# A change to a kernel

A Trainium2 kernel in raw Bass. Each change is traced through the code before it is run; then its result is given, and at the end why.

## The inputs

The reference program's inputs, by name, type and shape:

~~~text
L0_attn_x: float32 [16, 256, 128]
L0_attn_W_in: float32 [128, 512]
L0_attn_conv_w: float32 [4, 1, 256]
L0_attn_conv_b: float32 [256]
L0_attn_W_x: float32 [256, 96]
L0_attn_W_dt: float32 [64, 256]
L0_attn_b_dt: float32 [256]
L0_attn_A_log: float32 [256, 16]
L0_attn_D: float32 [256]
L0_attn_W_out: float32 [256, 128]
L0_ffn_gate_w: float32 [128, 64]
L0_ffn_gate_b: float32 [64]
L0_ffn_w1: float32 [64, 128, 512]
L0_ffn_b1: float32 [64, 512]
L0_ffn_w2: float32 [64, 512, 128]
L0_ffn_b2: float32 [64, 128]
~~~

## The kernel

This version passes the check below. Parts that the changes do not touch are left out, as marked.

~~~python
import concourse.bass as bass
from concourse import mybir
from contextlib import ExitStack
FP = mybir.dt.float32
BF = mybir.dt.bfloat16
I32 = mybir.dt.int32
U32 = mybir.dt.uint32
ALU = mybir.AluOpType
ACT = mybir.ActivationFunctionType
P = 128
T = 4096
D = 128
NI = T // P
E = 64
CAP = 64
H = 512
HC = H // P
# ... lines 18 to 21 left out
BS, SEQ = 16, 256
C2 = 2
NS = 16
DTR = 64
KC = 4
CH = 512
NQ = T // CH
# ... lines 29 to 32 left out
NCG = C2 * P // CW
# ... lines 34 to 60 left out
                  hT=PAIRS, y_psum=PAIRS, yo=PAIRS, gdiag=K * NI // 4 * 3, sum=8, x=8, x4=K * 8)
def macaron(nc, x_in, W_in, conv_w, conv_b, W_x, W_dt, b_dt, A_log, D_w, W_out,
            gate_w, gate_b, w1, b1, w2, b2, out):
    ctx = ExitStack()
    with ctx:
        def sb(name, shape, dt=FP):
            return ctx.enter_context(nc.sbuf_tensor(name, shape, dt))
        xn_dram = [nc.dram_tensor(f"xn_dram{f}", [T, D], FP).ap() for f in range(2)]
        y_dram = [nc.dram_tensor(f"y_dram{f}", [K * T, D], FP).ap() for f in range(2)]
        c_dram = nc.dram_tensor("c_dram", [NQ, CC, NS, CH], FP).ap()
        dt_dram = nc.dram_tensor("dt_dram", [NQ, SLOTS, C2 * P, CH], FP).ap()
        b2_dram = nc.dram_tensor("b2_dram", [3, E, D], BF).ap()
        X = sb("X", [P, NI, D])
        R1 = sb("R1", [P, 4096])
        R2 = sb("R2", [P, 4096])
        BIG = sb("BIG", [P, 32768])
        ident = sb("ident", [P, P])
        zeros = sb("zeros", [P, 128])
        gw = sb("gw", [P, E])
# ... lines 80 to 86 stand in the diff
        Wdt = sb("Wdt", [DTR + 1, C2 * P])
        Wout = sb("Wout", [P, C2, D])
        An4 = sb("An4", [P, NCG, GS])
        fold64 = sb("fold64", [P, 64])
        fold32 = sb("fold32", [P, CW])
        state_more = sb("state_more", [P, 2, C2 * CH])
        stack = sb("stack", [P, T], BF)
        st = sb("st", [P, NI, 6])
        mv = sb("mv", [P, NI, 2])
        rstd = sb("rstd", [P, NI])
        nmr = sb("nmr", [P, NI])
        gate = sb("gate", [P, NI, K])
        gsum = sb("gsum", [P, NI])
        low = sb("low", [P, K, NI], BF)
        high = sb("high", [P, 1])
        earlier = sb("earlier", [P, P], BF)
        ones = sb("ones", [P, P], BF)
        one = sb("one", [1, P])
        ixb = sb("ixb", [P, K, NI], BF)
        ci = sb("ci", [P, PAIRS], I32)
        si = sb("si", [P, PAIRS], I32)
        gtmp = sb("gtmp", [P, 1])
        tok_idx = sb("tok_idx", [P, PAIRS], I32)
        row_idx = sb("row_idx", [P, PAIRS], I32)
# ... lines 111 to 115 left out
        b2_rows = small[0:E, 1440:1440 + D]
        b2_parts = small[0:E, 1568:1568 + 3 * D // 2].bitcast(BF).rearrange("e (w d) -> e w d", w=3)
        b2_rest = small[0:E, 1760:1760 + D]
        code_sb = small[:, 1152:1152 + CAP]
        rf = small[:, 1280:1280 + 5 * PAIRS].rearrange("p (m j) -> p m j", m=5)
        XN = R1[:, :].rearrange("p (i d) -> p i d", d=D)
        XT = R2[:, :]
        wbuf = [BIG[:, 2048 * s:2048 * s + 2048] for s in range(RING)]
        wbuf += [R1[:, 2048:4096], state_more[:, :, :].rearrange("p u n -> p (u n)")]
        w1s = [w[:, 0:1024].rearrange("p (a h) -> p a h", a=2) for w in wbuf]
        w2s = [w[:, 1024:2048].rearrange("p (a c d) -> p a c d", a=2, c=HC) for w in wbuf]
        B0 = 2048 * RING
        V = R2[:, 0:3072].bitcast(BF).rearrange("p (k e i) -> p k e i", k=K, i=NI)
        mask = R2[:, 3072:3328].bitcast(BF).rearrange("p (e q) -> p e q", q=NQ)
        running = R2[:, 3328:3840].rearrange("p (e q) -> p e q", q=NQ)
        marks = BIG[:, B0:B0 + 1024].bitcast(BF).rearrange("p (e i) -> p e i", i=NI)
        prefix = BIG[:, B0 + 1024:B0 + 2048].bitcast(BF).rearrange("p (e i) -> p e i", i=NI)
        W = BIG[:, B0 + 2048:B0 + 8192].bitcast(BF)\
# ... lines 134 to 139 stand in the diff
        hb = [BIG[:, B1 + 1024 + 512 * u:B1 + 1536 + 512 * u] for u in range(2)]
        hT = [BIG[:, B1 + 2048 + 512 * u:B1 + 2560 + 512 * u].rearrange("p (c n) -> p c n", c=HC)
              for u in range(2)]
        xt = [BIG[:, B1 + 3072 + 128 * u:B1 + 3200 + 128 * u] for u in range(2)]
        yo = [BIG[:, B1 + 3328 + 128 * s:B1 + 3456 + 128 * s] for s in range(RING)]
        b2s = [BIG[0:3, B1 + 4352 + 128 * s:B1 + 4480 + 128 * s].bitcast(BF).rearrange("w (a d) -> w a d", a=2)
               for s in range(RING)]
        B2 = B1 + 4352 + 128 * RING
        iotaE = BIG[:, B2:B2 + 1024].bitcast(BF).rearrange("p (e i) -> p e i", i=NI)
        place = [BIG[:, c:c + 1024].bitcast(BF).rearrange("p (n i) -> p n i", i=NI)
                 for c in (B0, B0 + 1024, B1 + 3072)]
        assert B2 + 1024 <= 32768
        xg = [R1[:, 128 * s:128 * s + 128] for s in range(RING)]
        gdiag = [R2[:, :], BIG[:, B0:B0 + 4096], BIG[:, B0 + 4096:B0 + 8192]]
        YK = BIG[:, 0:K * 4096].rearrange("p (k i d) -> p k i d", k=K, d=D)
        dA = BIG[:, 0:6144].rearrange("p (u b g t) -> p u b g t", u=6, b=2, g=2)
        state = [BIG[:, 6144 + 1024 * u:7168 + 1024 * u] for u in range(3)]
        prod = [BIG[:, 9216 + 1024 * u:10240 + 1024 * u].rearrange("p (b g t) -> p b g t", b=2, g=2) for u in range(RP)]
        dB = [BIG[:, 16384 + 4096 * u:20480 + 4096 * u].rearrange("p (k n s) -> p k n s", k=4, n=NS) for u in range(2)]
        HH = [BIG[:, 24576 + 1024 * u:25600 + 1024 * u].rearrange("p (h t) -> p h t", h=C2) for u in range(3)]
        SG = [BIG[:, 27648 + 1024 * u:28672 + 1024 * u].rearrange("p (h t) -> p h t", h=C2) for u in range(2)]
        dtR = [w.rearrange("p (b t) -> p b t", b=2) for w in
               [BIG[:, 29696 + 512 * u:30208 + 512 * u] for u in range(6)] + [R1[:, 512 * u:512 * u + 512] for u in range(2)]]
        XTp = [R1[:, 1024 + 520 * u:1024 + 520 * u + 2 * 259].rearrange("p (b t) -> p b t", b=2) for u in range(2)]
# ... lines 164 to 167 left out
        DT, DTU = [state_more[:, u, :].rearrange("p (h t) -> p h t", h=C2) for u in range(2)]
        dT = [small[:, 1024 * u:1024 * u + 1024].rearrange("p (k c) -> p k c", k=4) for u in range(2)]
        ps = ctx.enter_context(nc.psum_tensor("ps", [P, 8, 512], FP))
        L = ps[:, 0:4, :].rearrange("p g (k e) -> p (g k) e", e=E)
        G = Sems(ctx, nc, "g")
        M = Sems(ctx, nc, "m")
# ... lines 174 to 180 left out
        def ln_vector(e, S, before_stats=None):
# ... lines 182 to 197 left out
            step(nc.vector.tensor_scalar(v, mv[:, :, 1], EPS, None, ALU.add))
            step(nc.vector.tensor_single_scalar(z.bitcast(I32), v.bitcast(I32), 1, ALU.arith_shift_right))
            step(nc.vector.tensor_scalar(rstd[:, :].bitcast(I32), z.bitcast(I32), -1.0, float(0x5F3759DF),
                                         ALU.mult, ALU.add))
            for k in range(3):
                step(nc.vector.tensor_tensor(y, rstd[:, :], rstd[:, :], ALU.mult))
                step(nc.vector.scalar_tensor_tensor(out=z, in0=y, scalar=-0.5, in1=v, op0=ALU.mult, op1=ALU.mult))
                step(nc.vector.scalar_tensor_tensor(out=rstd[:, :], in0=z, scalar=1.5, in1=rstd[:, :],
                                                    op0=ALU.add, op1=ALU.mult))
            step(nc.vector.scalar_tensor_tensor(out=nmr[:, :], in0=mv[:, :, 0], scalar=-1.0, in1=rstd[:, :],
                                                op0=ALU.mult, op1=ALU.mult))
        def ln_normalise(e, S):
            for i in range(NI):
                if i % 4 < 3:
                    nc.vector.tensor_scalar(XN[:, i, :], X[:, i, :], mv[:, i, 0:1], rstd[:, i:i + 1],
                                            ALU.subtract, ALU.mult).then_inc(S("normed"), 1)
        def ln_scalar(e, S, ST):
            e.wait_ge(*ST.at("rstd", STAT_TOTALS["rstd"]))
            for i in range(3, NI, 4):
                nc.scalar.activation(XN[:, i, :], X[:, i, :], ACT.Identity, bias=nmr[:, i:i + 1],
                                     scale=rstd[:, i:i + 1]).then_inc(S("normed_act"), 1)
# ... lines 219 to 226 left out
        def ln_copy(e, S, g):
            e.wait_ge(*S.at("transposed", g + 1))
            src = ps[:, 4 + g % 4, :].rearrange("d (k p) -> d k p", k=4)
            dst = XT.rearrange("d (i p) -> d i p", i=NI)[:, 4 * g:4 * g + 4, :]
# ... lines 231 to 238 left out
        def moe_sync(e, S, f):
# ... lines 240 to 272 left out
            if f == 0:
                for k in range(K):
                    e.dma_start(y_dram[0][k * T:(k + 1) * T, :].rearrange("(p i) d -> p i d", p=P),
                                zeros[:, :].unsqueeze(1).broadcast_to([P, 32, 128])).then_inc(S("zeroed"), 16)
# ... lines 277 to 286 left out
        def moe_scalar(e, S, LS, f):
# ... lines 288 to 292 left out
            for k in range(K):
                e.wait_ge(*S.at("V", k + 1))
                nc.scalar.activation(W[:, k, 0], V[:, k], ACT.Copy, scale=high[:, 0:1]).then_inc(S("WH"), 1)
# ... lines 296 to 308 left out
            def gate_diagonals(j, s, r):
                if s % 4 == 3:
                    return
                for k in range(K):
                    nc.scalar.activation(gdiag[k][:, bass.ds(P * j, P)], ident[:, :], ACT.Copy,
                                         scale=gate[:, bass.ds(j, 1), k]).then_inc(S("gdiag"), 1)
# ... lines 315 to 332 left out
        def moe_tensor(e, S, LS, f):
            def logits(g):
                e.wait_ge(*LS.at("xT", 2 * g + 2))
                for k in range(8):
                    i = 8 * g + k
                    last = nc.tensor.matmul(ps[:, g, E * k:E * k + E], XT[:, i * P:i * P + P], gw[:, :],
# ... lines 339 to 342 left out
            else:
                e.wait_ge(M("x"), NQ)
            for g in range(4):
                nc.tensor.matmul(ps[:, g, :], one[:, :], gb[:, :].unsqueeze(1).broadcast_to([1, 8, E]),
# ... lines 347 to 437 left out
        def moe_vector(e, S, LS, f, before_stats=None):
# ... lines 439 to 449 left out
            nc.vector.tensor_tensor(gate[:, :, :], m8[:, :, 0:K], m8[:, :, 0:1].broadcast_to([P, NI, K]),
# ... lines 451 to 453 left out
            for k in range(K):
                nc.vector.tensor_tensor(V[:, k], iotaE, ixb[:, k, :].unsqueeze(1).broadcast_to([P, E, NI]),
                                        ALU.is_equal).then_inc(S("V"), 1)
            for k in range(1, K):
# ... lines 458 to 460 left out
                nc.vector.tensor_tensor(marks, V[:, 0] if k == 1 else marks, V[:, k], ALU.add)\
                    .then_inc(S("marks"), 1)
            nc.vector.tensor_tensor(W[:, 0, 1], V[:, 0], low[:, 0, :].unsqueeze(1).broadcast_to([P, E, NI]),
                                    ALU.mult).then_inc(S("WL"), 1)
            e.wait_ge(*S.at("before", 1))
            e.wait_ge(*S.at("mask", 2))
            nc.vector.tensor_tensor_scan(running.rearrange("p e q -> p (e q)"), mask.rearrange("p e q -> p (e q)"),
                                         ps[:, 7, :], 0.0, ALU.mult, ALU.add).then_inc(S("running"), 1)
# ... lines 469 to 471 left out
            nc.vector.tensor_tensor(prefix_j[:, 0], ps[:, 4, :].rearrange("p (e q) -> p e q", q=NQ), running,
                                    ALU.add).then_inc(S("prefix"), 1)
            for j in range(1, 4):
                e.wait_ge(*S.at("prefix", j))
                nc.vector.tensor_tensor(prefix_j[:, j], prefix_j[:, j - 1], marks_j[:, j - 1], ALU.add)\
                    .then_inc(S("prefix"), 1)
            e.wait_ge(*S.at("prefix", 4))
            nc.vector.tensor_tensor(picked, V, prefix.unsqueeze(1).broadcast_to([P, K, E, NI]), ALU.mult)\
                .then_inc(S("picked"), 1)
            half = E // 2
            for n in range(6):
                e.wait_ge(*S.at("picked", n + 1))
                nc.vector.tensor_tensor(picked[:, :, 0:half], picked[:, :, 0:half], picked[:, :, half:2 * half],
                                        ALU.add).then_inc(S("picked"), 1)
                half //= 2
            e.wait_ge(*S.at("picked", 7))
            for k in range(K):
                nc.vector.tensor_tensor(place[k], iotaE, picked[:, k, 0:1, :].broadcast_to([P, CAP, NI]),
# ... lines 490 to 495 left out
            nc.vector.scalar_tensor_tensor(out=gate[:, :, :], in0=gate[:, :, :], scalar=0.5,
                                           in1=gsum[:, :].unsqueeze(2).broadcast_to([P, NI, K]),
                                           op0=ALU.mult, op1=ALU.mult).then_inc(S("gs"), 1)
# ... lines 499 to 505 left out
            base, tok, k32, row, empty = [rf[:, m, :] for m in range(5)]
# ... lines 507 to 511 left out
            nc.vector.tensor_scalar(base, high_part, float(NI), float(-NI), ALU.mult, ALU.add).then_inc(S("decode"), 1)
            e.wait_ge(*S.at("decode", 3))
            nc.vector.tensor_tensor(tok, base, si[:, :], ALU.add).then_inc(S("decode"), 1)
# ... lines 515 to 517 left out
            nc.vector.tensor_scalar(empty, high_part, 0.0, float(2 * K * T), ALU.is_equal, ALU.mult)\
                .then_inc(S("decode"), 1)
            e.wait_ge(*S.at("decode", 5))
            nc.vector.scalar_tensor_tensor(out=row, in0=k32, scalar=float(T // NI), in1=tok,
                                           op0=ALU.mult, op1=ALU.add).then_inc(S("decode"), 1)
            e.wait_ge(*S.at("decode", 8))
            nc.vector.tensor_tensor(row_idx[:, :], row, empty, ALU.add).then_inc(S("decode"), 1)
# ... lines 525 to 531 left out
            def bias1(j, s, r):
# ... lines 533 to 535 left out
                bias = b1T[:, bass.ds(2 * HC * j, 2 * HC)].unsqueeze(2).broadcast_to([P, 2 * HC, CAP])
                nc.vector.tensor_tensor(hb[s % 2].rearrange("p (c n) -> p c n", n=CAP),
                                        ps[:, 3 + s % 2, :].rearrange("p (c n) -> p c n", n=CAP), bias,
                                        ALU.add).then_inc(S("hb"), 1)
# ... lines 540 to 548 left out
        def moe_residual(e, S, f, g):
            i = 4 * g + 3
            e.wait_ge(G(f"yk{PIECE[g]}"), 16 * K * (f + 1))
            for k in range(K):
                if k:
                    e.wait_ge(*S.at("x4", K * g + k))
                nc.vector.scalar_tensor_tensor(out=X[:, i, :], in0=YK[:, k, i, :], scalar=gate[:, i, k:k + 1],
                                               in1=X[:, i, :], op0=ALU.mult, op1=ALU.add).then_inc(S("x4"), 1)
                if k == 0:
                    e.wait_ge(*S.at("sum", g + 1))
                    t = X[:, 4 * g:4 * g + 3, :].rearrange("p i d -> p (i d)")
                    nc.vector.tensor_tensor(t, t, ps[:, g, 0:3 * D], ALU.add).then_inc(S("x"), 1)
# ... lines 561 to 568 left out
        def moe_pool(e, S, LS, f):
# ... lines 570 to 576 left out
            for k in range(1, K):
                e.wait_ge(*S.at("V", k + 1))
                nc.gpsimd.tensor_tensor(W[:, k, 1], V[:, k], low[:, k, :].unsqueeze(1).broadcast_to([P, E, NI]),
                                        ALU.mult).then_inc(S("WL_pool"), 1)
# ... lines 581 to 604 left out
        def wait(e, name, value):
            if value > 0:
                e.wait_ge(M(name), value)
        def place_of(n):
            return n // 8, n // 4 % 2, n % 4
        def mamba_sync(e):
# ... lines 611 to 617 left out
            for b in range(-1, NQ):
                if b >= 0:
# ... lines 620 to 622 left out
                    for slot in range(SLOTS):
                        e.dma_start(Cf[b % 2][CW * slot:CW * slot + CW].rearrange("p g b t -> p (g b t)"),
                                    c_dram[b].rearrange("r (s g) t -> s r (g t)", s=SLOTS)[slot].unsqueeze(1)
                                    .broadcast_to([CC, CW // CC, GS * CH])).then_inc(M("c_loaded"), 16)
                    load_rows(b, 1)
                if 1 <= b <= 2 * K:
                    r0 = (b - 1) * (T // 2)
                    e.dma_start(y_dram[1][r0:r0 + T // 2, :].rearrange("(p i) d -> p i d", p=P),
                                zeros[:, :].unsqueeze(1).broadcast_to([P, 16, 128])).then_inc(M("zeroed"), 16)
                f = b + 1
                if f < NQ:
                    wait(e, "bc", f + 1)
                    e.dma_start(c_dram[f].rearrange("r n t -> n r t"),
                                bc[NS:2 * NS, :].unsqueeze(1).broadcast_to([NS, CC, CH])).then_inc(M("c_stored"), 16)
                    for h in range(C2):
                        wait(e, "dt", 2 * f + h + 1)
                        e.dma_start(dt_dram[f, :, h * P:h * P + P, :].rearrange("k p t -> p k t"),
                                    DT[:, h, :].unsqueeze(1).broadcast_to([P, SLOTS, CH])).then_inc(M(f"dt_stored{h}"), 16)
        def mamba_tensor(e):
            def transposes(f):
                wait(e, "xn", f + 1)
                wait(e, "gate", 2 * f - 2)
# ... lines 645 to 657 stand in the diff
                                 start=True, stop=True).then_inc(M("gate_psum"), 1)
            def x_proj(b):
                wait(e, "x", b - 2)
                wait(e, "dtuT", 2 * b)
                wait(e, "h", b + 1)
                for h in range(C2):
                    last = nc.tensor.matmul(ps[0:DTR + 2 * NS, 7, :], Wx[:, h, :], HH[b % 3][:, h, :],
                                            start=(h == 0), stop=(h == C2 - 1))
                last.then_inc(M("x_psum"), 1)
            def block_of(row, k):
                return row.rearrange("p (m k) -> p k m", k=4)[:, k]
            def b_transposes(b):
                wait(e, "bc", b + 1)
                wait(e, "y", 2 * b - 3)
                for k in range(4):
                    last = nc.tensor.transpose(ps[:, 4, NS * k:NS * k + NS], block_of(bc[0:NS, :], k),
                                               ident[DTR:DTR + NS, DTR:DTR + NS])
                last.then_inc(M("bt_psum"), 1)
            def dt_proj(b, h):
                wait(e, "bc", b + 1)
                nc.tensor.matmul(ps[:, 6 + h, :], Wdt[:, h * P:h * P + P], ts, start=True, stop=True)\
                    .then_inc(M("dt_psum"), 1)
            def dtu_transposes(b, m):
                wait(e, "dtu", 2 * b + 2)
                if m == 0:
                    wait(e, "gate", 2 * b)
                else:
                    wait(e, "dtuT", 2 * b + 1)
                for k in range(2):
                    for h in range(C2):
                        last = nc.tensor.transpose(ps[:, 7, C2 * P * k + P * h:C2 * P * k + P * h + P],
                                                   block_of(DTU[:, h, :], 2 * m + k), ident[:, :])
                last.then_inc(M("dtuT_psum"), 1)
            def dbu(st):
                q, n = divmod(st, STEPS)
                h, gp, j = place_of(n)
                c0 = P * h + CW * j
                wait(e, "scanned", st - 1)
                if n == 0:
                    wait(e, "diag", 4 * q + 4)
                    wait(e, "dtuT", 2 * q + 2)
                for k in range(4):
                    for b in range(2):
                        for slot in range(SLOTS):
                            n0 = GS * slot + 2 * gp
                            last = nc.tensor.matmul(
                                ps[CW * slot:CW * slot + CW, 2 * (st % 2) + b, :]
                                .rearrange("p (g s k) -> p k g s", g=2, k=4)[:, k],
                                dT[q % 2][64 * b:64 * b + 64, k, c0:c0 + CW],
                                dB[q % 2][64 * b:64 * b + 64, k, n0:n0 + 2, :], start=True, stop=True)
                last.then_inc(M("dbu"), 1)
            def skip(q, h):
                if h == 0:
# ... lines 711 to 717 stand in the diff
                    .then_inc(M("skip"), 1)
            def sum_states(q, h, gp, g):
                st = STEPS * q + 8 * h + 4 * gp
                wait(e, "prod", st + 4)
                for j in range(SLOTS):
                    last = nc.tensor.matmul(ps[CW * j:CW * j + CW, 4 + h, :], fold32[:, :], prod[(st + j) % RP][:, :, g, :],
                                            start=False, stop=(gp == 1 and g == 1))
                if g == 1:
                    last.then_inc(M("summed"), 1)
            def out_proj(q, j0, j1):
                if j0 == 0:
                    wait(e, "y", 2 * q + 2)
                    wait(e, "dtuT", min(2 * NQ, 2 * q + 6))
                    wait(e, "x", q)
                for j in range(j0, j1):
                    for h in range(C2):
                        last = nc.tensor.matmul(ps[:, 7, P * j:P * j + P],
                                                SG[q % 2][:, h, :].rearrange("p (t j) -> p j t", j=4)[:, j],
                                                Wout[:, h, :], start=(h == 0), stop=(h == C2 - 1))
# ... lines 737 to 743 stand in the diff
                run, prev, back, front = 0 <= q < NQ, q >= 1, 0 <= b < NQ, f < NQ
                for n in range(STEPS):
                    if 0 <= STEPS * q + n + 2 < STEPS * NQ:
                        dbu(STEPS * q + n + 2)
                    if n == 0 and prev:
                        sum_states(q - 1, 1, 1, 0)
                    if n == 1:
                        if prev:
                            sum_states(q - 1, 1, 1, 1)
                        if back:
                            dtu_transposes(b, 0)
                    if n == 2 and front:
                        transposes(f)
                    if n == 3:
                        if back:
                            dtu_transposes(b, 1)
                        if run:
                            skip(q, 0)
                    if n == 4:
# ... lines 763 to 778 stand in the diff
                        sum_states(q, 0, 1, 1)
                    if n == 10 and front:
                        x_proj(f)
                    if n == 11 and run:
                        skip(q, 1)
                    if n == 12:
                        if run:
                            sum_states(q, 1, 0, 0)
                        if front:
                            dt_proj(f, 0)
                            dt_proj(f, 1)
                    if n == 13:
                        if run:
                            sum_states(q, 1, 0, 1)
                        if front:
                            b_transposes(f)
                    if n == 15 and back:
                        gates(b, 0)
                        gates(b, 1)
        def mamba_scalar(e):
            def normalise(q):
                wait(e, "t_psum", q)
                for j in range(4):
                    i = 4 * q + j
                    last = nc.scalar.activation(XNc[:, j, :], X[:, i, :], ACT.Identity, bias=nmr[:, i:i + 1],
                                                scale=rstd[:, i:i + 1])
                last.then_inc(M("xn"), 1)
            def xt_copy(f):
                wait(e, "t_psum", f + 1)
                wait(e, "gate_psum", 2 * f - 2)
                for bb in range(2):
                    last = nc.scalar.activation(XTp[f % 2][:, bb, KC - 1:].rearrange("d (p j) -> d j p", j=4),
                                                ps[:, 6, :].rearrange("d (j b p) -> d b j p", j=4, b=2)[:, bb],
                                                ACT.Copy)
                last.then_inc(M("XT"), 1)
# ... lines 814 to 828 stand in the diff
                    nc.scalar.activation(SG[q % 2], SG[q % 2], ACT.Silu).then_inc(M("sg"), 1)
                nc.scalar.preload_act_table_set("natural_log_exp_and_others")
            def x_parts(b):
                wait(e, "x_psum", b + 1)
                wait(e, "dt_psum", 2 * b)
                nc.scalar.activation(ts[0:DTR, :], ps[0:DTR, 7, :], ACT.Copy)
                wait(e, "bt_psum", b)
                wait(e, "c_stored", 16 * b)
                nc.scalar.activation(bc, ps[DTR:DTR + 2 * NS, 7, :], ACT.Copy).then_inc(M("bc"), 1)
            def softplus_rest(b, h):
                m = 2 * b + h + 1
                wait(e, "dt_psum", m)
                wait(e, "dtuT_psum", 2 * b)
                z = DTU[:, h, :]
                nc.scalar.activation(z, ps[:, 6 + h, :], ACT.Abs).then_inc(M("soft"), 1)
                wait(e, "soft", 3 * m - 2)
                nc.scalar.activation(z, z, ACT.Exp, scale=-1.0).then_inc(M("soft"), 1)
                wait(e, "soft", 3 * m - 1)
                nc.scalar.activation(z, z, ACT.Ln, bias=1.0).then_inc(M("soft"), 1)
# ... lines 848 to 851 left out
            def decays(st):
# ... lines 853 to 856 left out
                    wait(e, f"dt_rows{h}", 16 * SLOTS * (q + 1))
                wait(e, "scanned", st - 5)
                for g in range(2):
                    last = nc.scalar.activation(dA[:, st % 6, :, g, 1:SEQ], dtR[cg][:, :, 1:SEQ], ACT.Exp,
                                                scale=An4[:, cg, 2 * gp + g:2 * gp + g + 1])
                last.then_inc(M("dA"), 1)
            e.wait_ge(*LST[1].at("rstd", STAT_TOTALS["rstd"]))
            e.wait_ge(M("pads"), 4)
            normalise(0)
            for q in range(-2, NQ):
                b, f = q + 1, q + 2
                run, back, front = 0 <= q < NQ, 0 <= b < NQ, f < NQ
                for n in range(STEPS):
                    if 0 <= STEPS * q + n + 4 < STEPS * NQ:
                        decays(STEPS * q + n + 4)
                    if n == 2 and back:
                        dtu_copy(b, 0)
                    if n == 3 and front:
# ... lines 875 to 885 stand in the diff
                    if n == 11 and front:
                        x_parts(f)
                    if n == 13 and front:
                        softplus_rest(f, 0)
                    if n == 14 and front:
                        softplus_rest(f, 1)
                    if n == 15 and back:
                        gate_copy(b, 0)
                        gate_copy(b, 1)
        def mamba_vector(e):
            ln_vector(e, LST[1], lambda i: moe_residual_ahead(e, F[0], i))
            for u in range(2):
                nc.vector.memset(XTp[u][:, :, 0:KC - 1], 0.0).then_inc(M("pads"), 1)
            nc.vector.memset(ts[DTR:DTR + 1, :], 1.0).then_inc(M("pads"), 1)
            nc.vector.memset(dA[:, :, :, :, 0:1].rearrange("p u b g t -> p (u b g) t"), 0.0).then_inc(M("pads"), 1)
            def diagonal(b, k):
                wait(e, "bt_psum", b + 1)
# ... lines 903 to 918 stand in the diff
                nc.vector.scalar_tensor_tensor(out=DT[:, h, :], in0=ps[:, 6 + h, :], scalar=0.0, in1=DTU[:, h, :],
                                               op0=ALU.max, op1=ALU.add).then_inc(M("dt"), 1)
            def y_out(q, h):
                wait(e, "summed", 4 * q + 2 * h + 2)
                wait(e, "sg", q + 1)
                nc.vector.tensor_tensor(SG[q % 2][:, h, :], ps[:, 4 + h, :], SG[q % 2][:, h, :], ALU.mult)\
                    .then_inc(M("y"), 1)
            def scan(st):
                wait(e, "dA", st + 1)
                wait(e, "dbu", st + 1)
                wait(e, "prod", st - 2)
                u = 2 * (st % 2)
                nc.vector.tensor_tensor_scan(state[st % 3], dA[:, st % 6].rearrange("p b g t -> p (b g t)"),
                                             ps[:, u:u + 2, :].rearrange("p b n -> p (b n)"), 0.0, ALU.mult, ALU.add)\
                    .then_inc(M("scanned"), 1)
            wait(e, "pads", 4)
            for q in range(-2, NQ + 1):
                b, f = q + 1, q + 2
                run, prev, back, front = 0 <= q < NQ, q >= 1, 0 <= b < NQ, f < NQ
                for n in range(STEPS):
                    if run:
                        scan(STEPS * q + n)
                    if n <= 1 and back:
# ... lines 942 to 950 stand in the diff
                        y_out(q, 0)
                    if n >= 14 and front:
                        diagonal(f, n - 14)
                        dt(f, n - 14)
        def mamba_residual(e, q):
            e.wait_ge(M("o_psum"), q + 1)
            t = X[:, 4 * q:4 * q + 4, :].rearrange("p i d -> p (i d)")
            nc.vector.tensor_tensor(t, t, ps[:, 7, :], ALU.add).then_inc(M("x"), 1)
        def mamba_residual_ahead(e, i):
            if i == NI - 4:
                mamba_residual(e, NQ - 1)
            if i % 4 == 0:
                e.wait_ge(M("x"), i // 4 + 1)
        def mamba_pool(e):
            def times_c(st):
                q, n = divmod(st, STEPS)
                gp = place_of(n)[1]
                wait(e, "scanned", st + 1)
# ... lines 969 to 972 left out
                nc.gpsimd.tensor_tensor(prod[st % RP], state[st % 3].rearrange("p (b g t) -> p b g t", b=2, g=2),
                                        Cf[q % 2][:, 2 * gp:2 * gp + 2].rearrange("p g b t -> p b g t"), ALU.mult)\
                    .then_inc(M("prod"), 1)
            def dtu(b, h):
                wait(e, "dt", 2 * b + h + 1)
                wait(e, "h", b + 1)
                nc.gpsimd.tensor_tensor(DTU[:, h, :], DT[:, h, :], HH[b % 3][:, h, :], ALU.mult)\
                    .then_inc(M("dtu"), 1)
            for q in range(-2, NQ):
                for n in range(STEPS):
                    if n < C2 and q + 1 >= 0 and q + 1 < NQ:
                        dtu(q + 1, n)
                    if q >= 0:
                        times_c(STEPS * q + n)
        block = ctx.enter_context(nc.Block())
        @block.sync
        def _(e):
            xv = x_in.rearrange("(q b) (r j) d -> q (b r) (j d)", b=2, j=4)
            for q in range(NQ):
                e.dma_start(X[:, 4 * q:4 * q + 4, :].rearrange("p j d -> p (j d)"), xv[q]).then_inc(G(f"x{q // 2}"), 16)
            e.dma_start(gw[:, :], gate_w).then_inc(G("gwb"), 16)
            e.dma_start(gb[:, :], gate_b.rearrange("(a n) -> a n", a=1)).then_inc(G("gwb"), 16)
            e.dma_start(rows, b1).then_inc(G("rows"), 16)
            e.dma_start(b2_rows, b2).then_inc(G("b2"), 16)
# ... lines 997 to 1006 stand in the diff
            e.dma_start(Wout[:, :, :], W_out.rearrange("(h p) n -> p h n", p=P)).then_inc(G("mw"), 16)
            e.wait_ge(G("zero"), 3)
            moe_sync(e, F[0], 0)
            mamba_sync(e)
            e.wait_ge(M("o_psum"), NQ)
            moe_sync(e, F[1], 1)
            for i0, i1 in OUT_PIECES:
                e.wait_ge(*F[1].at("x", i1 // 4))
                e.wait_ge(*F[1].at("x4", K * i1 // 4))
                ov = out.rearrange("(q b) (r j) d -> q (b r) (j d)", b=2, j=4)
                for q in range(i0 // 4, i1 // 4):
                    e.dma_start(ov[q], X[:, 4 * q:4 * q + 4, :].rearrange("p j d -> p (j d)")).then_inc(G("out"), 16)
            e.wait_ge(G("out"), 16 * NQ)
        @block.gpsimd
        def _(e):
            def expert_numbers():
                nc.gpsimd.iota(iotaE, pattern=[[1, E], [0, NI]], base=0, channel_multiplier=0,
                               allow_small_or_imprecise_dtypes=True).then_inc(G("code"), 1)
            nc.gpsimd.memset(vrow, 0.0).then_inc(G("zero"), 1)
# ... lines 1026 to 1035 left out
            nc.gpsimd.memset(earlier[:, :], -1.0).then_inc(G("ones"), 1)
            nc.gpsimd.memset(ones[:, :], 1.0).then_inc(G("ones"), 1)
            nc.gpsimd.memset(one[:, :], 1.0).then_inc(G("ones"), 1)
            e.wait_ge(G("ones"), 3)
            nc.gpsimd.affine_select(out=earlier[:, :], in_=earlier[:, :], compare_op=ALU.is_gt, fill=0.0, base=1,
                                    pattern=[[-1, P]], channel_multiplier=1).then_inc(G("code"), 1)
            e.wait_ge(G("ident"), 1)
            nc.gpsimd.tensor_tensor(fold64[:, :], ident[:, 0:64], ident[:, 64:128], ALU.add).then_inc(G("fold"), 1)
            e.wait_ge(G("fold"), 1)
            nc.gpsimd.tensor_tensor(fold32[:, :], fold64[:, 0:CW], fold64[:, CW:2 * CW], ALU.add)\
                .then_inc(G("fold"), 1)
            e.wait_ge(G("b2"), 16)
            nc.gpsimd.tensor_copy(b2_parts[:, 0, :], b2_rows).then_inc(G("b2_split"), 1)
            e.wait_ge(G("b2_split"), 1)
            nc.gpsimd.tensor_tensor(b2_rest, b2_rows, b2_parts[:, 0, :], ALU.subtract).then_inc(G("b2_split"), 1)
            e.wait_ge(G("b2_split"), 2)
            nc.gpsimd.tensor_copy(b2_parts[:, 1, :], b2_rest).then_inc(G("b2_split"), 1)
            e.wait_ge(G("b2_split"), 3)
            nc.gpsimd.tensor_tensor(b2_parts[:, 2, :], b2_rest, b2_parts[:, 1, :], ALU.subtract)\
# ... lines 1055 to 1060 stand in the diff
            expert_numbers()
            moe_pool(e, F[1], LNS[1], 1)
            for s in range(RING):
                e.wait_ge(G(f"scattered{s}"), 2 * 16 * ROUNDS)
        @block.scalar
        def _(e):
            for c in range(HC):
                e.wait_ge(G("biasT"), c + 1)
                nc.scalar.activation(b1T[:, :].rearrange("p (j c a) -> p c a j", a=2, c=HC)[:, c],
                                     ps[:, 4 + c, 0:E].rearrange("p (a j) -> p a j", a=2), ACT.Copy)\
                    .then_inc(G("bias"), 1)
            for h in range(C2):
                e.wait_ge(G("vT"), h + 1)
                nc.scalar.activation(vcol[:, h, :], ps[:, 2 + h, 0:8], ACT.Copy).then_inc(G("vcol"), 1)
            e.wait_ge(G("An4"), 1)
            nc.scalar.activation(An4[:, :, :], ps[:, 1, 0:NCG * GS].rearrange("p (n g) -> p n g", g=GS), ACT.Exp)\
                .then_inc(G("A"), 1)
            e.wait_ge(G("A"), 1)
            nc.scalar.activation(An4[:, :, :], An4[:, :, :], ACT.Copy, scale=-1.0).then_inc(G("A"), 1)
            for h in range(C2):
                e.wait_ge(G("vcol"), h + 1)
                nc.scalar.activation(diagD[:, h, :], ident[:, :], ACT.Copy, scale=vcol[:, h, 1:2])\
                    .then_inc(M("diagD"), 1)
            moe_scalar(e, F[0], LNS[0], 0)
            e.wait_ge(G("A"), 2)
            mamba_scalar(e)
            moe_scalar(e, F[1], LNS[1], 1)
        @block.vector
        def _(e):
            moe_vector(e, F[0], LNS[0], 0, lambda i: e.wait_ge(G(f"x{i // 8}"), 32) if i % 8 == 0 else None)
            mamba_vector(e)
            moe_vector(e, F[1], LNS[1], 1, lambda i: mamba_residual_ahead(e, i))
            for g in range(8):
                moe_residual(e, F[1], 1, g)
        @block.tensor
        def _(e):
            e.wait_ge(G("ident"), 1)
            e.wait_ge(G("rows"), 16)
# ... lines 1099 to 1105 stand in the diff
            for h in range(C2):
                for j in range(SLOTS):
                    for slot in range(SLOTS):
                        cg = SLOTS * h + j
                        last = nc.tensor.matmul(ps[CW * slot:CW * slot + CW, 1, GS * cg:GS * cg + GS],
                                                ident[:, CW * j:CW * j + CW], An[:, h, GS * slot:GS * slot + GS],
                                                start=True, stop=True)
            last.then_inc(G("An4"), 1)
            e.wait_ge(G("vcol"), C2)
            e.wait_ge(G("A"), 1)
            e.wait_ge(G("bias"), HC)
            e.wait_ge(G("gwb"), 32)
            moe_tensor(e, F[0], LNS[0], 0)
            mamba_tensor(e)
            moe_tensor(e, F[1], LNS[1], 1)
_INS = ['L0_attn_x', 'L0_attn_W_in', 'L0_attn_conv_w', 'L0_attn_conv_b', 'L0_attn_W_x', 'L0_attn_W_dt',
        'L0_attn_b_dt', 'L0_attn_A_log', 'L0_attn_D', 'L0_attn_W_out', 'L0_ffn_gate_w', 'L0_ffn_gate_b',
        'L0_ffn_w1', 'L0_ffn_b1', 'L0_ffn_w2', 'L0_ffn_b2']
_OUTS = [((BS, SEQ, D), 'float32')]
# ... lines 1125 to 1140 left out
~~~

## The check

Each version is built for the chip and then run in the instruction-level simulator with its race detector on. The run must end, and the outputs must be finite and agree with the reference within bounds. A version can fail by a data race, a semaphore race, a deadlock, NaN or inf, wrong values, a read of memory that it has not written, or a refusal by the build. The simulator fills memory that was never written with NaN and refuses most reads of bytes that still belong to an earlier tile.

## Change 1, to the kernel above

~~~diff
--- before.py
+++ after.py
@@ -80,7 +80,7 @@
         gb = sb("gb", [1, E])
         b1T = sb("b1T", [P, PAIRS * HC * 2])
         Wg = sb("Wg", [P, C2 * P])
-        Wr = sb("Wr", [P, C2 * P])
+        Wk = sb("Wk", [P, KC, C2 * P])
         vcol = sb("vcol", [P, C2, 8])
         Wx = sb("Wx", [P, C2, DTR + 2 * NS])
         diagD = sb("diagD", [P, C2, P])
@@ -134,6 +134,7 @@
             .rearrange("p (k w e i) -> p k w e i", k=K, w=2, i=NI)
         B1 = B0 + 8192
         vrow = BIG[0:8, B1:B1 + C2 * P]
+        Wraw = BIG[:, B1 + 256:B1 + 256 + C2 * P]
         An = BIG[:, B1 + 512:B1 + 512 + C2 * NS].rearrange("p (h n) -> p h n", h=C2)
         picked = BIG[:, B1:B1 + 3072].bitcast(BF).rearrange("p (k e i) -> p k e i", k=K, i=NI)
         hs = [BIG[:, B1 + 512 * u:B1 + 512 * u + 512] for u in range(2)]
@@ -645,13 +646,17 @@
                 for j in range(4):
                     last = nc.tensor.transpose(ps[:, 6, j * P:j * P + P], XNc[:, j, :], ident[:, :])
                 last.then_inc(M("t_psum"), 1)
-            def raw(f, h):
-                if h == 0:
-                    wait(e, "XT", f + 1)
-                else:
-                    wait(e, "y", 2 * f - 4)
-                nc.tensor.matmul(ps[:, 6 - h, :], Wr[:, h * P:h * P + P], XTp[f % 2][:, :, KC - 1:KC - 1 + SEQ],
-                                 start=True, stop=True).then_inc(M("raw_psum"), 1)
+            def raw(f, h, k0, k1):
+                if k0 == 0:
+                    if h == 0:
+                        wait(e, "XT", f + 1)
+                    else:
+                        wait(e, "y", 2 * f - 4)
+                for k in range(k0, k1):
+                    last = nc.tensor.matmul(ps[:, 6 - h, :], Wk[:, k, h * P:h * P + P], XTp[f % 2][:, :, k:k + SEQ],
+                                            start=(k == 0), stop=(k == KC - 1))
+                if k1 == KC:
+                    last.then_inc(M("raw_psum"), 1)
             def gates(b, h):
                 wait(e, "dt", min(2 * NQ, 2 * b + 3 + h))
                 nc.tensor.matmul(ps[:, 6 + h, :], Wg[:, h * P:h * P + P], XTp[b % 2][:, :, KC - 1:KC - 1 + SEQ],
@@ -711,7 +716,7 @@
                     wait(e, "diag", min(4 * NQ, 4 * q + 8))
                     wait(e, "y", 2 * q - 1)
                 else:
-                    wait(e, "tap", min(6 * NQ, 6 * q + 18))
+                    wait(e, "raw", min(2 * NQ, 2 * q + 6))
                     wait(e, "y", 2 * q)
                 wait(e, "h", q + 1)
                 nc.tensor.matmul(ps[:, 4 + h, :], diagD[:, h, :], HH[q % 3][:, h, :], start=True, stop=False)\
@@ -737,7 +742,7 @@
                 if j1 == 4:
                     last.then_inc(M("o_psum"), 1)
             e.wait_ge(M("pads"), 4)
-            e.wait_ge(G("mw"), 16 * 6)
+            e.wait_ge(G("Wk"), 1)
             e.wait_ge(M("diagD"), C2)
             for q in range(-2, NQ + 1):
                 b, f = q + 1, q + 2
@@ -763,16 +768,22 @@
                         if run:
                             sum_states(q, 0, 0, 0)
                         if front:
-                            raw(f, 0)
+                            raw(f, 0, 0, 2)
                     if n == 5:
                         if run:
                             sum_states(q, 0, 0, 1)
                         if front:
-                            raw(f, 1)
-                    if n == 6 and prev:
-                        out_proj(q - 1, 0, 2)
-                    if n == 7 and prev:
-                        out_proj(q - 1, 2, 4)
+                            raw(f, 0, 2, KC)
+                    if n == 6:
+                        if prev:
+                            out_proj(q - 1, 0, 2)
+                        if front:
+                            raw(f, 1, 0, 2)
+                    if n == 7:
+                        if front:
+                            raw(f, 1, 2, KC)
+                        if prev:
+                            out_proj(q - 1, 2, 4)
                     if n == 8 and run:
                         sum_states(q, 0, 1, 0)
                     if n == 9 and run:
@@ -814,15 +825,15 @@
             def raw_copy(f, h):
                 wait(e, "raw_psum", 2 * f + h + 1)
                 wait(e, "skip", 2 * f - 4)
-                nc.scalar.activation(HH[f % 3][:, h, :], ps[:, 6 - h, :], ACT.Identity, bias=vcol[:, h, 0:1],
-                                     scale=vcol[:, h, 1 + KC:2 + KC]).then_inc(M("raw"), 1)
+                nc.scalar.activation(HH[f % 3][:, h, :], ps[:, 6 - h, :], ACT.Identity, bias=vcol[:, h, 0:1])\
+                    .then_inc(M("raw"), 1)
             def gate_copy(b, h):
                 wait(e, "gate_psum", 2 * b + h + 1)
                 wait(e, "o_psum", b - 1)
                 nc.scalar.activation(SG[b % 2][:, h, :], ps[:, 6 + h, :], ACT.Copy).then_inc(M("gate"), 1)
             def silus(q, f, run, front):
                 if front:
-                    wait(e, "tap", 6 * f + 6)
+                    wait(e, "raw", 2 * f + 2)
                     nc.scalar.activation(HH[f % 3], HH[f % 3], ACT.Silu).then_inc(M("h"), 1)
                 if run:
                     wait(e, "gate", 2 * q + 2)
@@ -875,11 +886,11 @@
                         xt_copy(f)
                     if n == 4 and back:
                         dtu_copy(b, 1)
-                    if n == 5 and front:
+                    if n == 6 and front:
                         raw_copy(f, 0)
-                    if n == 6 and front:
+                    if n == 8 and front:
                         raw_copy(f, 1)
-                    if n == 8 and q + 3 < NQ:
+                    if n == 7 and q + 3 < NQ:
                         normalise(q + 3)
                     if n == 9 and (run or front):
                         silus(q, f, run, front)
@@ -903,16 +914,6 @@
                 nc.vector.tensor_tensor(dB[b % 2][:, k], fold64[:, :].unsqueeze(1).broadcast_to([P, NS, 64]),
                                         ps[:, 4, NS * k:NS * k + NS].unsqueeze(2).broadcast_to([P, NS, 64]), ALU.mult)\
                     .then_inc(M("diag"), 1)
-            def tap(f, h, k):
-                back = KC - 1 - k
-                if k:
-                    wait(e, "tap", 6 * f + 3 * h + k)
-                else:
-                    wait(e, "raw", 2 * f + h + 1)
-                o = HH[f % 3][:, h, :].rearrange("p (b t) -> p b t", b=2)[:, :, back:]
-                row = ps[:, 6 - h, :].rearrange("p (b t) -> p b t", b=2)[:, :, 0:SEQ - back]
-                nc.vector.scalar_tensor_tensor(out=o, in0=row, scalar=vcol[:, h, 2 + k:3 + k], in1=o,
-                                               op0=ALU.mult, op1=ALU.add).then_inc(M("tap"), 1)
             def dt(b, h):
                 wait(e, "soft", 3 * (2 * b + h + 1))
                 wait(e, f"dt_stored{h}", 16 * b)
@@ -942,9 +943,6 @@
                         diagonal(b, 2 + n)
                     if n == 2 and prev:
                         y_out(q - 1, 1)
-                    if 6 <= n <= 8 and front:
-                        for m in range(2 * n - 12, 2 * n - 10):
-                            tap(f, m // 3, m % 3)
                     if n == 9 and prev and run:
                         mamba_residual(e, q - 1)
                     if n == 11 and run:
@@ -997,10 +995,11 @@
             e.wait_ge(G("zero"), 1)
             for k, v in enumerate((conv_b, D_w)):
                 e.dma_start(vrow[k:k + 1, :], v.rearrange("(a c) -> a c", a=1)).then_inc(G("vr"), 16)
-            e.dma_start(vrow[2:2 + KC, :], conv_w.rearrange("k o c -> k (o c)")).then_inc(G("vr"), 16)
             e.dma_start(An[:, :, :], A_log.rearrange("(h p) n -> p h n", p=P)).then_inc(G("vr"), 16)
-            e.dma_start(Wr[:, :], W_in[:, 0:C2 * P]).then_inc(G("mw"), 16)
+            e.dma_start(Wraw, W_in[:, 0:C2 * P]).then_inc(G("mw"), 16)
             e.dma_start(Wg[:, :], W_in[:, C2 * P:2 * C2 * P]).then_inc(G("mw"), 16)
+            e.dma_start(Wk[:, :, :].rearrange("p k c -> p (k c)"),
+                        conv_w.rearrange("k o c -> o (k c)").broadcast_to([P, KC * C2 * P])).then_inc(G("mw"), 16)
             e.dma_start(Wx[:, :, :], W_x.rearrange("(h p) n -> p h n", p=P)).then_inc(G("mw"), 16)
             e.dma_start(Wdt[0:DTR, :], W_dt).then_inc(G("mw"), 16)
             e.dma_start(Wdt[DTR:DTR + 1, :], b_dt.rearrange("(a c) -> a c", a=1)).then_inc(G("mw"), 16)
@@ -1055,6 +1054,9 @@
                 .then_inc(G("b2_split"), 1)
             e.wait_ge(G("b2_split"), 4)
             e.dma_start(b2_dram.rearrange("w e d -> e w d"), b2_parts).then_inc(G("b2_stored"), 16)
+            e.wait_ge(G("mw"), 16 * 7)
+            nc.gpsimd.tensor_tensor(Wk[:, :, :], Wk[:, :, :], Wraw.unsqueeze(1).broadcast_to([P, KC, C2 * P]),
+                                    ALU.mult).then_inc(G("Wk"), 1)
             moe_pool(e, F[0], LNS[0], 0)
             mamba_pool(e)
             e.wait_ge(M("o_psum"), NQ)
@@ -1099,7 +1101,7 @@
             for c in range(HC):
                 nc.tensor.transpose(ps[:, 4 + c, 0:E], rows.rearrange("e (p c) -> e c p", c=HC)[:, c, :],
                                     ident[0:E, 0:E]).then_inc(G("biasT"), 1)
-            e.wait_ge(G("vr"), 16 * 4)
+            e.wait_ge(G("vr"), 16 * 3)
             for h in range(C2):
                 nc.tensor.transpose(ps[:, 2 + h, 0:8], vrow[:, h * P:(h + 1) * P], ident[0:8, 0:8])\
                     .then_inc(G("vT"), 1)
~~~

### Trace

1. The diff, hunk by hunk:
 - `Wr` [P,256] becomes `Wk` [P,4,256].
 - `Wraw` is named at BIG columns B1+256 to B1+511.
 - `raw` becomes four matmuls per half, banks 6 and 5, split in two calls.
 - `skip(q,1)` waits on `raw` instead of `tap`.
 - Tensor's start wait becomes `G("Wk")` 1.
 - PE slots change: `raw(f,0)` at n=4,5 and `raw(f,1)` at n=6,7.
 - `raw_copy` loses its scale; `silus` waits on `raw`.
 - Scalar slots become 6, 8 and 7 for the two copies and `normalise`.
 - Vector loses `tap` and its loop.
 - Sync drops the conv rows of `vrow`, loads `Wraw` in place of `Wr` and adds one load, `Wk`.
 - Pool multiplies `Wk` by `Wraw`.
 - The `vr` wait falls from 64 to 48.

2. Do the four taps compute the old convolution? Before, `raw_copy` scaled by `vcol[:, h, 5:6]`, conv row 3, with no delay, and `tap` k used `vcol[:, h, 2 + k:3 + k]`, delay 3-k. Now output t of tap k reads `XTp[...][:, :, k:k + SEQ]` at t+k, and `xt_copy` places token t at column t+3. That is token t+k-3, a delay of 3-k, with weight `conv_w[k] * W_in`. The sums are equal up to fp32 rounding. Bias is still added once by `bias=vcol[:, h, 0:1]`.

3. Who writes columns 0 to 2 of XTp, now read for the first time? `nc.vector.memset(XTp[u][:, :, 0:KC - 1], 0.0)` runs for both u and both batches. Tensor keeps `e.wait_ge(M("pads"), 4)`. Later `xt_copy` writes only from column 3. Buffers XTp[0] and XTp[1] are R1 columns 1024..1541 and 1544..2061; `dtR` in R1 ends at 1023. The place of `XNc` is left out, but it already could not overlap the token columns on either side of the batch-1 pad. The first pad of each buffer borders the printed neighbours only, so no printed writer of the Mamba phase but the memset touches it.

4. Weights: `Wk` is loaded by DMA from `conv_w.rearrange("k o c -> o (k c)")`. The old `k (o c)` view fed KC rows of 256, so o has size 1 and k steps 256 elements; k and c merge to 1024 contiguous elements. The broadcast is on the source and each destination element is named once. The `mw` increments are Wraw, Wg, Wk, Wx, Wdt, b_dt row and Wout: seven, matching `e.wait_ge(G("mw"), 16 * 7)`. Only the full total is awaited, so the Trainium skill's warning about DMA semaphore partial counts (DMA: Bandwidth & Descriptors) is met. Pool then writes `Wk` in place and increments; tensor waits for that. The operands are fp32 in SBUF, [P,4,256] each, legal on Pool. Wx, Wdt and Wout, once covered by tensor's own `mw` wait, are covered through Pool's.

5. Can that Pool wait deadlock? Sync issues all seven loads before `e.wait_ge(G("zero"), 3)`, needing only `zero` 1 before them, which Pool's vrow memset gives at its start. Tensor waits for `Wk` only inside `mamba_tensor`. No printed cycle exists.

6. `vr`: conv_b, D_w and An give 3 increments, 48, as tensor waits. Rows 2 to 7 of `vrow` hold zeros from the memset, so the transpose of 8 rows reads written bytes. Only vcol columns 0 and 1 are still used.

7. Wraw's bytes: vrow ends at B1+255 and An starts at B1+512, so all three are disjoint. `picked` covers B1 to B1+3071 and is written by vector in the first MoE. Is that after Pool's read of Wraw? Vector writes it after `prefix` 4, which follows `running`, which waits `*S.at("mask", 2)` and `before`. The writer of `mask`, and what `moe_pool` does first, are in left-out lines. If Pool writes the mask there, its queue order after the product plus the wait closes this; otherwise the race stays possible. The printed lines do not decide it. The later expert buffers need routing data including `WL_pool`, given in `moe_pool`.

8. Bank 6. First trip f=0, q=-2: `transposes(0)` at n=2, `xt_copy` at scalar n=3, then `raw(0,0,0,2)` waits `XT` 1 and starts the group. At n=5 k=2,3 continue. Between them come dbu (banks 0 to 3) and `sum_states(q,0,0,1)` (bank 4). The skill's PSUM page limits a start's clear to its own bank and quadrants, so the partial sum survives. `raw_psum` becomes 1 after k=3. Next bank 6 writer is `dt_proj(f,0)`, waiting `bc` f+1, reached through h and raw.

9. Bank 5, middle trip q=2, f=4: `raw(4,1,0,2)` waits `y` 4, which is `y_out(1,1)` at vector n=2, the last reader. Calls at n=6 and n=7 are separated by dbu only; out_proj writes bank 7 and lies outside. `raw_copy(4,1)` gives `raw` 10. `skip(2,1)` waits min(16, 2*2+6)=10: exact. For q=6 and 7 it waits 16, the total 2*NQ with NQ=8. No step leaves bank 5 unguarded.

10. HH: `raw_copy(f,h)` waits `skip` 2f-4, the end of `skip(f-3,1)`, last user of HH[f%3]. `silus` waits `raw` 2f+2, both halves complete, before in-place Silu. Removed vector taps leave no second writer. x_proj, dtu and skip wait on `h`. XTp[f%2] is rewritten at f+2 after `gate_psum` 2f+2; those gate matmuls follow all raw matmuls on PE, which complete in program order per the skill's TensorE page.

11. Could new slots cross? Scalar n=6 has issued decays through 16q+10, needing `scanned` 16q+5. PE n=5 needs `scanned` 16q+6, fed by decays up to 16q+5 from scalar n=1. PE n=6 out_proj(q-1) needs `dtuT` 2q+4, given by `dtu_copy(b,1)` at scalar n=4, and `y` 2q from n=2. PE n=7 needs `scanned` 16q+8, with decays issued at n=3. Scalar n=8 then gets raw_psum 2f+2. `normalise(q+3)` at n=7 waits `t_psum` f+1, from PE n=2. At the last f=7, q=5, `q + 3 < NQ` is false. The order closes.

12. Space: growth is 3072 B per partition. Printed allocations, with K=3, CW=32 and 32 pairs: X, R1, R2 and BIG take 180224; ident through diagD 9536; Wdt through fold32 2560; state_more and stack 16384; st through row_idx 3720. That makes 212424 B against about 208 KiB. The left-out lines 111 to 115 may hold more (`small`, `m8`), so the total cannot be formed. A separate `small` of at least 7552 B would put even the passing version at 216904, above 208 KiB, meaning a higher limit there; an aliased one leaves only a few hundred B. A refusal stays a possibility.

13. No fault follows from printed lines. The two open risks are Wraw against `picked`, resting on who writes `mask`, and the unseen space total. The riskiest new read, XTp's pads, is closed by `e.wait_ge(M("pads"), 4)`. The forecast is a pass.

Verdict before the run: it passes the check (chance of passing: 82 in 100).

### Result

The version failed with a data race.

~~~text
PsumBankConflict: PSUM bank conflict (core 0): PE WRITE(ps) and the earlier DVE READ(ps) both use PSUM bank 4, partitions 0-31, and nothing orders them: the earlier instruction is DVE instruction #416 and engine PE is only synchronized with DVE instructions through #414.
Prior Instruction I-4305 : DVE TensorTensor wait:S[m_bt_psum]>=1 out=[dt.float32@BIG_set+19456:[[32768, 128], [1, 1024]]] in=[dt.float32@fold64_set:[[64, 128], [0, 16], [1, 64]], dt.float32@ps_set+2096:[[4096, 128], [1, 16], [0, 64]]] op=AluOpType.mult  update:S[m_diag]++1
Current Instruction I-6807 :  PE Matmult wait:S[m_bc]>=2 out=[dt.float32@ps_set+2048:[[4096, 128], [1, 16]]] in=[dt.float32@ident_set+8256:[[128, 16], [1, 16]], dt.float32@R1_set+265232:[[4096, 16], [4, 128]]] start_tensor_calc=True stop_tensor_calc=True is_transpose=True tile_size=(32, 128) tile_position=(64, 0) 
~~~

## Trying a fix

The DVE read waits on `bt_psum` 1 and writes BIG 19456, which is 16384 + 3·1024: `diagonal(0, 3)`, issued at vector q=-1, n=1. The PE write waits on `bc` 2: `b_transposes(1)` at q=-1, n=13. Its `wait(e, "y", 2 * b - 3)` is empty for b=1, and `skip`, which waits on `diag`, starts at q=0. PE knows DVE only through `dt(0,1)`, #414, via `dtu`. Before, vector issued `tap(1, ...)` after this diagonal, and tap, `silus`, `h`, `x_proj`, `bc` carried the order. Replacing `wait(e, "tap", 6 * f + 6)` by the `raw` wait cut it. From b=2 the `y` wait follows the previous block's diagonals. `b_transposes(b)` must wait for all 4b earlier diagonals itself, since it overwrites what they read. The other printed waits showed no second place.

~~~diff
--- before.py
+++ after.py
@@ -675,4 +675,5 @@
                 wait(e, "bc", b + 1)
                 wait(e, "y", 2 * b - 3)
+                wait(e, "diag", 4 * b)
                 for k in range(4):
                     last = nc.tensor.transpose(ps[:, 4, NS * k:NS * k + NS], block_of(bc[0:NS, :], k),
~~~

At b=1 the wait is `diag` 4, reached exactly by `diagonal(0, 3)`; at b=0 it is skipped. In general the 4b diagonals are all issued by vector n=1 of the same trip and need only `bt_psum` b, from the trip before, so no cycle forms. No memory is added. The remaining risk is another order that `tap` carried, in a left-out line; banks 5, 6 and 7, HH, DTU and dB have their own printed waits. A pass is likely. Chance of passing: 88 in 100.

The patched version passed the check.

The run confirms that one wait orders PE behind the four diagonals; the patched version was not run on a chip. It cures the fault, keeps the whole change and gives up at most an overlap at b=1, since from b=2 the order was already there. The forecast's "need only `bt_psum` b" is false: `dt` and, from q=0, `scan` precede diagonals in Vector's queue. No printed cycle follows. The try's "must wait for all 4b earlier diagonals itself" is too strict: an order through another wait serves as well, as it does from b=2. No other place shows.

## Why change 1 failed

The rule is in the message and in the Trainium skill's PSUM page: order engines by bank and quadrant. From b=2, `skip(b-2, 0)` at n=3 also waits `diag` 4b; at q=-1 `dbu(0)` waits `diag` 4 only at n=14. A chip has no order either: an overlap would collide, and an early write would replace B values.

The trace in hindsight. No step visited bank 4's `b_transposes`. Step 10 disposed of the removed block with "Removed vector taps leave no second writer", checking HH only, as if `tap` ordered nothing else. Step 13's "No fault follows from printed lines" is too sure, since the waits that leave bank 4 open are printed, that of `dtu_copy` behind `dtuT` apart. Listing the waits of `b_transposes(1)` and tracing `bc` back would have shown it.

Step 8 puts `sum_states(q,0,0,1)` and dbu inside the first trip, but at q=-2 neither runs; its conclusion about bank 6 stands. Step 12 takes 7552 B for a separate `small`, yet `dT` reaches column 2048, so it would be at least 8192 B, and the passing sum 217544 B. The kernel built, so the space doubt falls. The `Wraw` against `picked` doubt of step 7 concerns lines that the patched version also has, and it passed there.

To carry over. When a block is removed from one engine, list every wait that reached that engine through its semaphore, and recheck every PSUM bank and SBUF buffer whose reuse relied on that chain, especially in pipeline fill trips where waits go negative and `run` steps are absent.
